# A change to a kernel

A Trainium2 kernel in raw Bass. Each change is traced through the code before it is run; then its result is given, and at the end why.

## The inputs

From the reference program:

~~~python
kernel_name = 'mk_gnn_resnorm_d1_gnn_r16_65e711'
~~~

The reference program's inputs, by name, type and shape:

~~~text
x: float32 [3125, 128]
src: int32 [100000]
dst: int32 [100000]
L0_gnn_ln1_g: float32 [2, 128]
L0_gnn_ln1_b: float32 [2, 128]
L0_gnn_Wl: float32 [2, 128, 256]
L0_gnn_bl: float32 [2, 256]
L0_gnn_Wr: float32 [2, 128, 256]
L0_gnn_br: float32 [2, 256]
L0_gnn_att: float32 [2, 2, 128]
L0_gnn_gat_b: float32 [2, 256]
L0_gnn_proj_W: float32 [2, 256, 128]
L0_gnn_proj_b: float32 [2, 128]
L0_gnn_ln2_g: float32 [2, 128]
L0_gnn_ln2_b: float32 [2, 128]
L0_gnn_W1: float32 [2, 128, 512]
L0_gnn_b1: float32 [2, 512]
L0_gnn_W2: float32 [2, 512, 128]
L0_gnn_b2: float32 [2, 128]
~~~

## The kernel

This version passes the check below. Parts that the changes do not touch are left out, as marked.

~~~python
from contextlib import ExitStack
import concourse.bass as bass
from concourse import mybir
F32 = mybir.dt.float32
BF16 = mybir.dt.bfloat16
I32 = mybir.dt.int32
I16 = mybir.dt.int16
ALU = mybir.AluOpType
ACT = mybir.ActivationFunctionType
AX = mybir.AxisListType.X
P = 128
N, D, H, L, MLP, E = 3125, 128, 2, 2, 512, 100000
HD = H * D
EPS = 1e-5
SLOPE = 0.2
K = 2
UE = K * P
NU = -(-E // UE)
UJ = -(-NU // P)
ULAST = E - (NU - 1) * UE
W = 32
S = 16
HW = H * W
NB = -(-N // W)
NT = -(-N // P)
NP = NT * P
M = 2
ROWS = 18
TILE = 16
NO = -(-(NU + 1) // M)
RING = 16
RELS = 4
TJ = -(-E // (P * P))
EFULL = (TJ - 1) * P * P
ETILES = (E - EFULL) // P
EREST = E - EFULL - ETILES * P
RC = D + 2
PAD = 1 << 13
BIG = 2.0 ** 100
TOP = 2.0 ** 96
SLOTS = 32
TRASH = SLOTS
DRIFT = 32
REST_ROWS = N - (NT - 1) * P
PIECES = -(-P // REST_ROWS)
LAST_WIN = (N - 1) // S - 1
LOST_SLOT = (LAST_WIN + 1) % SLOTS
LOST = (LAST_WIN - SLOTS + 1) // 8 + 1
CUBE = 0.044715
ROOT = 0.7978845608028654
UT = 5
assert NT % UT == 0 and N * UE == 8 * E and RING * 8 == P and K == 2 and RING % M == 0
def gnn(nc, x, src, dst, ln1_g, ln1_b, Wl, bl, Wr, br, att, gat_b, proj_W, proj_b, ln2_g, ln2_b, W1, b1,
        W2, b2, out):
    tables = [nc.dram_tensor(f"table{i}", (NP + P, H * RC), F32, kind="Internal").ap() for i in range(L)]
    xr_splits = [nc.dram_tensor(f"xr_split{i}", (3 * (NP + P), HD), BF16, kind="Internal").ap() for i in range(L)]
    x_mid = nc.dram_tensor("x_mid", (NP + P, D), F32, kind="Internal").ap()
    rel_d = nc.dram_tensor("rel_d", (UJ * P * UE,), I16, kind="Internal").ap()
    with ExitStack() as ctx:
        def sb(name, shape, dt):
            return ctx.enter_context(nc.sbuf_tensor(name, shape, dt))
# ... lines 62 to 69 left out
        sel = sb("sel", [P, H, 3, W], F32)
# ... lines 71 to 98 left out
        acc = sb("acc", [P, SLOTS + 1, D + 1], F32)
        psum_z = [ctx.enter_context(nc.psum_tensor(f"psum{i}", [P, 512], F32)) for i in range(8)]
        sems = []
        def end_phase():
            nums = sorted(q.num for q in sems)
            runs = [i for i in range(len(nums)) if i == 0 or nums[i] != nums[i - 1] + 1] + [len(nums)]
            for i, j in zip(runs, runs[1:]):
                nc.gpsimd.dma_reset(range(nums[i], nums[j - 1] + 1))
                nc.gpsimd.sem_clear(range(nums[i], nums[j - 1] + 1))
            nc.all_engine_barrier()
            sems.clear()
        names = [0]
        def scratch(build, *args):
            names[0] += 1
            with ExitStack() as inner:
                def sbi(name, shape, dt):
                    return inner.enter_context(nc.sbuf_tensor(f"{name}_{names[0]}", shape, dt))
                with ExitStack() as si:
                    def semi(name):
                        sems.append(si.enter_context(nc.semaphore(f"{name}_{names[0]}")))
                        return sems[-1]
                    build(nc, sbi, semi, psum_z, *args)
                    end_phase()
# ... lines 122 to 150 left out
def setup(nc, sb, sem, ps, g):
# ... lines 152 to 185 left out
    last = sb("last", [P, NU], F32)
# ... lines 187 to 210 left out
    NFULL = N // P
    FU = NU // P
    LISTS = 16 * 8
    with nc.Block() as block:
# ... lines 215 to 242 left out
            def const(ins):
                n[0] += 1
                ins.then_inc(consts, 1)
                pool.wait_ge(consts, n[0])
# ... lines 247 to 275 left out
        CONSTS = 15 + K * H
        @block.vector
        def _(v):
            n = [0]
            def link(ins):
                n[0] += 1
                ins.then_inc(chain, 1)
                v.wait_ge(chain, n[0])
# ... lines 284 to 362 left out
            for j in range(2 * TJ):
                v.wait_ge(turned, j + 1)
                to = src_t[:, j, :] if j < TJ else dst_t[:, (j - TJ) * P:(j - TJ) * P + P]
                v.tensor_copy(to, ps[3 + j % 2][:, 0:P]).then_inc(copied, 1)
            v.wait_ge(copied, 2 * TJ)
# ... lines 368 to 373 left out
        def _(act):
            act.wait_ge(averaged, 1)
            def tick(k, at, turn):
                i = at(0)
                hold(act, squared, i)
                act.activation(ps[7][:, 0:D], tile(xs, i), ACT.Square, bias=g["neg_mean"][:, bass.ds(i, 1)],
                               accum_out=g["var"][:, bass.ds(i, 1)]).then_inc(squared, 1)
            tiles(act, tick, 0, 0)
            act.wait_ge(squared, NT)
        @block.tensor
        def _(pe):
# ... lines 385 to 394 left out
            for j in range(2 * TJ):
                if j >= 2:
                    pe.wait_ge(copied, j - 1)
                pe.transpose(ps[3 + j % 2][:, 0:P], src_f[:, j, :] if j < TJ else dst_df[:, j - TJ, :],
                             g["ident"][:, :]).then_inc(turned, 1)
def hold(eng, semaphore, value, gate=None):
    if isinstance(value, int) and value <= 0:
        return
    eng.wait_ge(semaphore, value)
    if gate is not None:
        eng.sem_inc(gate)
def tiles(eng, tick, lo, tail):
    for k in range(2 * UT):
        tick(k % UT, lambda c, k=k: k + c, k // UT)
    with eng.Fori(2, NT // UT) as g:
        r = {c: eng.snap(g * UT + c) for c in range(lo, UT + 1)}
        for k in range(UT):
            tick(k, lambda c, k=k: r[k + c], g)
    for k in range(tail):
        tick(k, lambda c, k=k: NT + k + c, NT // UT)
def has(i, lag):
    return not isinstance(i, int) or 0 <= i - lag < NT
def tile(ap, i):
    return ap[:, bass.ds(i, 1), :].rearrange("p a d -> p (a d)")
def row_bc(ap, n):
    return ap.unsqueeze(2).to_broadcast([ap.shape[0], ap.shape[1], n])
def load_weights(sp, w, given, layer, first, others):
    l1 = slice(layer, layer + 1)
    def column(i, name):
        return w["gcol"][:, i:i + 1], given[name][l1].rearrange("l f -> f l")
    for done, loads in (
        (first, [
# ... lines 427 to 449 left out
def project_nodes(nc, sb, sem, ps, wts, given, s):
# ... lines 451 to 479 left out
    FIRST, OTHERS = 16 * 8, 16 * (9 + 17)
    bank_t = [0, 1, 2, 0, 1]
    bank_p = [3, 4, 5, 3, 4]
    with nc.Block() as block:
        @block.sync
        def _(sp):
            load_weights(sp, w, given, 0, weights_in, others_in)
            load_weights(sp, wts[1], given, 1, others_in, others_in)
            def tick(k, at, turn):
                i = at(0)
                if has(i, 3):
                    hold(sp, row_ready, at(-2), gate)
                    sp.dma_start(s["tables"][0][bass.ds(at(-3) * P, P), :],
                                 row[:, (k - 3) % UT, :, :].rearrange("p h c -> p (h c)")
                                 ).then_inc(row_out[(k - 3) % UT], 16)
                if has(i, 5):
                    hold(sp, split_ready, at(-4), gate)
                    sp.dma_start(s["xr_splits"][0][bass.ds(at(-5) * (3 * P), 3 * P), :
                                               ].rearrange("(n q) c -> n (q c)", q=3),
                                 split[:, k, :, :].rearrange("p q c -> p (q c)")).then_inc(split_out[k], 16)
# ... lines 500 to 523 left out
        def _(v):
            n = [0]
            def link(ins):
                n[0] += 1
                ins.then_inc(chain, 1)
                v.wait_ge(chain, n[0])
# ... lines 530 to 533 left out
            def tick(k, at, turn):
                i = at(0)
                if has(i, 0):
                    hold(v, xn_turned, at(-4))
                    v.tensor_scalar(xn[:, k, :], tile(xs, i), neg_mean[:, bass.ds(i, 1)], rstd[:, bass.ds(i, 1)],
                                    ALU.add, ALU.mult).then_inc(xn_ready, 1)
                if has(i, 2):
                    kk = (k - 2) % UT
                    pp = ps[bank_p[kk]]
                    hold(v, proj_ready, at(-1))
                    hold(v, row_out[kk], (turn if k >= 2 else turn - 1) * 16)
                    v.tensor_tensor(row[:, kk, :, 0:D], pp[:, 0:HD].rearrange("p (h d) -> p h d", h=H),
                                    w["blr"][:, 0:HD].rearrange("p (h d) -> p h d", h=H), ALU.add
# ... lines 547 to 564 left out
        def _(act):
# ... lines 566 to 568 left out
            def tick(k, at, turn):
# ... lines 570 to 575 left out
                if has(i, 3):
                    kk = (k - 3) % UT
                    hold(act, proj_read, at(-2))
                    hold(act, split_out[kk], (turn if k >= 3 else turn - 1) * 16)
                    act.copy(split[:, kk, 0, :], xrf[:, kk, :]).then_inc(hi_ready, 1)
                if has(i, 4):
                    kk = (k - 4) % UT
                    hold(act, rest_ready, at(-3))
                    act.copy(split[:, kk, 1, :], rest[:, kk, :]).then_inc(mid_ready, 1)
            tiles(act, tick, -4, 4)
        @block.tensor
        def _(pe):
            pe.wait_ge(weights_in, FIRST)
            def tick(k, at, turn):
                i = at(0)
                if has(i, 0):
                    hold(pe, xn_ready, at(1))
                    hold(pe, h_ready, at(-1))
                    pe.transpose(ps[bank_t[k]][:, 0:P], xn[:, k, :], s["ident"][:, :]).then_inc(xn_turned, 1)
                if has(i, 1):
                    kk = (k - 1) % UT
                    hold(pe, h_ready, at(0))
                    hold(pe, proj_read, at(-2))
                    pe.matmul(ps[bank_p[kk]][:, :], hT[:, kk, :], w["wlr"][:, :], start=True, stop=True
                              ).then_inc(proj_ready, 1)
            tiles(pe, tick, -2, 1)
def begin_layer(nc, sb, sem, ps, s, layer):
    state = sem("state")
    moved = sem("moved")
    with nc.Block() as block:
        @block.gpsimd
        def _(pool):
            pool.memset(s["step"][:, :], 0.0).then_inc(state, 1)
            pool.memset(s["count"][:, :], 0.0).then_inc(state, 1)
            pool.tensor_copy(s["win_col"][:, :], s["win_col0"][:, :]).then_inc(state, 1)
            pool.tensor_copy(s["row_no"][:, :], s["row_no0"][:, :]).then_inc(state, 1)
            pool.tensor_copy(s["at_x"][:, :], s["at_x0"][:, :]).then_inc(state, 1)
            pool.tensor_copy(s["at_s"][:, :], s["at_s0"][:, :]).then_inc(state, 1)
            pool.tensor_copy(s["at_a"][:, :], s["at_a0"][:, :]).then_inc(state, 1)
            pool.wait_ge(state, 7)
        @block.vector
        def _(v):
            v.memset(s["fresh"][:, 0:1], TOP).then_inc(moved, 1)
            v.memset(s["acc"][:, 0, :], 0.0).then_inc(moved, 1)
            v.tensor_scalar(s["tab_x"][:, :], s["at_x0"][:, :], 3.0 * S, None, ALU.mult).then_inc(moved, 1)
            v.tensor_copy(s["tab_a"][:, :], s["at_a0"][:, :]).then_inc(moved, 1)
            v.tensor_copy(s["tab_s"][:, :], s["tab_s0"][:, :]).then_inc(moved, 1)
            v.wait_ge(state, 7)
            set_dests(v, s, layer, moved, make_dests(v, s, layer, moved, 5))
def make_dests(v, s, layer, moved, n):
    valid = s["valid"][:, :]
    v.tensor_scalar(valid, s["tile_no"][:, :], 8.0, 8.0, ALU.mult, ALU.add).then_inc(moved, 1)
    v.wait_ge(moved, n + 1)
    v.tensor_scalar(valid, valid, s["count"][:, :], s["gen"][0:1, :], ALU.is_equal, ALU.subtract).then_inc(moved, 1)
    v.wait_ge(moved, n + 2)
    v.tensor_scalar(valid, valid, 1.0, 1.0, ALU.add, ALU.min).then_inc(moved, 1)
    v.wait_ge(moved, n + 3)
    n += 3
    for q in range(PIECES if layer == L - 1 else 1):
        d = s["dest"][:, q, :]
        v.tensor_scalar(d, s["tile_no"][:, :], float(P), float(REST_ROWS * q - lost_row(layer)), ALU.mult, ALU.add
                        ).then_inc(moved, 1)
        v.wait_ge(moved, n + 1)
        v.tensor_tensor(d, d, valid, ALU.mult).then_inc(moved, 1)
        n += 2
    return n
def set_dests(v, s, layer, moved, n):
    v.wait_ge(moved, n)
    for q in range(PIECES if layer == L - 1 else 1):
        v.tensor_scalar(s["tab_d"][:, q, :], s["dest"][:, q, :], float(lost_row(layer)), None, ALU.add
                        ).then_inc(moved, 1)
        n += 1
    v.wait_ge(moved, n)
def lost_row(layer):
    return (NT - 1) * P if layer == L - 1 else NP
def of_step(w):
    return [u for u in range(w * M, w * M + M) if 0 <= u < NU]
def behind(w):
    return [u for u in range(w * M - 1, w * M + M - 1) if 0 <= u < NU]
def behind_of(u):
    return (u + 1) // M
def node_step(t):
    return min(behind_of(t * TILE + 20), NO - 1) + 8
def edge_pass(nc, sb, sem, ps, wts, s, layer):
    last = layer == L - 1
    w, wn = wts[layer], wts[min(layer + 1, L - 1)]
    rows_in = [sem(f"rows_in{i}") for i in range(ROWS)]
    xr_in = [sem(f"xr_in{i}") for i in range(4 * M)]
    rel_in = [sem(f"rel_in{i}") for i in range(RING // RELS)]
    oh_ready = sem("oh_ready")
    z_ready = sem("z_ready")
    lz_ready = sem("lz_ready")
    diff_ready = sem("diff_ready")
    base_ready = sem("base_ready")
    score_ready = sem("score_ready")
    held = sem("held")
    low_ready = sem("low_ready")
    low2_ready = sem("low2_ready")
    both_ready = sem("both_ready")
    run_ready = sem("run_ready")
    next_ready = sem("next_ready")
    max_ready = sem("max_ready")
    carried = sem("carried")
    ex_ready = sem("ex_ready")
    ex_turned = sem("ex_turned")
    wgt_ready = sem("wgt_ready")
    sums_ready = sem("sums_ready")
    added = sem("added")
    half_added = sem("half_added")
    cleared = sem("cleared")
    begun = sem("begun")
    moved = sem("moved")
    listed = sem("listed")
    xo_in = [sem(f"xo_in{i}") for i in range(2)]
    staged = sem("staged")
    comb_ready = sem("comb_ready")
    den_ready = sem("den_ready")
    inv_ready = sem("inv_ready")
    an_ready = sem("an_ready")
    an_turned = sem("an_turned")
    gt_ready = sem("gt_ready")
    proj_ready = sem("proj_ready")
# ... lines 698 to 713 left out
    down_ready = sem("down_ready")
    z2_ready = sem("z2_ready")
    x2_ready = sem("x2_ready")
    mean1_ready = sem("mean1_ready")
# ... lines 718 to 720 left out
    xn1_ready = sem("xn1_ready")
    if last:
        x0_in = [sem(f"x0_in{i}") for i in range(2)]
        xe_ready = sem("xe_ready")
        y_out = [sem(f"y_out{i}") for i in range(2)]
    else:
        x2_out = [sem(f"x2_out{i}") for i in range(2)]
        ones_set = sem("ones_set")
        xn1_turned = sem("xn1_turned")
        h1_ready = sem("h1_ready")
        next_proj = sem("next_proj")
        row_made = sem("row_made")
        xrf_ready = sem("xrf_ready")
        row_ready = sem("row_ready")
        hi_ready = sem("hi_ready")
        rest_ready = sem("rest_ready")
        mid_ready = sem("mid_ready")
        split_ready = sem("split_ready")
        row_out = [sem(f"row_out{i}") for i in range(2)]
        split_out = [sem(f"split_out{i}") for i in range(2)]
    rows = sb("rows", [P, ROWS, K, H, RC], F32)
    relb = sb("relb", [3 * W, RING, UE], I16)
    oh = sb("oh", [3 * W, 2 * M, UE], BF16)
    xrw = sb("xrw", [3 * W, 4 * M, HD], BF16)
    lz = sb("lz", [P, M, H * UE], F32)
    diff = sb("diff", [P, RING * K, HW], BF16)
    base = sb("base", [P, 2 * M, K * H, W], F32)
    hold_s = sb("hold_s", [P, 4 * M, P], F32)
    low = sb("low", [P, M], F32)
    low2 = sb("low2", [HW, M], F32)
    both = sb("both", [HW, M], F32)
    nxt = sb("nxt", [HW, M], F32)
    peak = sb("peak", [P, 4 * M], F32)
    ex = sb("ex", [P, 2 * M, P], F32)
    wgt = sb("wgt", [P, 2 * M, K * HW], F32)
    hop = sb("hop", [1, NU], F32)
    ci = sb("ci", [1, 1], I32)
    cf = sb("cf", [1, 1], F32)
    tf = sb("tf", [1, NT + 1], F32)
    nm, acc = s["nm"], s["acc"]
    def two(name, shape, dt=F32):
        return [sb(f"{name}{i}", [P] + shape, dt) for i in range(2)]
    xo = two("xo", [D])
    stg = sb("stg", [P, 9, D + 1], F32)
    rden = two("rden", [H, 1])
    an = two("an", [H, D])
    gT = two("gT", [H, P])
    y1 = sb("y1", [P, D], F32)
    x1 = two("x1", [D])
    sums = sb("sums", [P, 4], F32)
    mean = sb("mean", [P, 4], F32)
    var = sb("var", [P, 4], F32)
    std = sb("std", [P, 4], F32)
    rstd = sb("rstd", [P, 4], F32)
    junk1 = sb("junk1", [P, D], F32)
    junk2 = sb("junk2", [P, D], F32)
    xn2 = two("xn2", [D])
    h2 = two("h2", [P])
    am = two("am", [MLP])
    am2 = sb("am2", [P, MLP], F32)
    arg = two("arg", [MLP])
    ge = two("ge", [MLP // P, P])
    y2 = sb("y2", [P, D], F32)
    x2 = two("x2", [D])
    xn1 = two("xn1", [D])
    if last:
        x0 = two("x0", [D])
        xe = two("xe", [D])
    else:
        xe = x2
        h1 = two("h1", [P])
        row = two("row", [H, RC])
        dots = sb("dots", [P, H, D], F32)
        xrf = two("xrf", [HD])
        rest = two("rest", [HD])
        split = two("split", [3, HD], BF16)
    HALF = RING // 2
    STEPS = NO + 7
    END = node_step(NT - 1) + 19
    def scores(g):
        return ps[2 + g % 2]
    def bank(t):
        return ps[6 + t % 2] if t < NT - 1 else ps[0]
    def col2(t):
        return 0 if t % 2 == 0 else 2
    def col1(t):
        return 3 if t % 2 == 0 else 1
    def nodes(i, at):
        return [t for t in range(NT) if node_step(t) + at == i]
    def place(u):
        return u % (4 * M)
    with nc.Block() as block:
        @block.gpsimd
        def _(pool):
            for u in range(NU):
                if u >= 2 * M and u % M == 0:
                    pool.wait_ge(z_ready, u - M)
                for t in range(K):
                    c = u * K + t
                    pool.indirect_dma_start(rows[:, u % ROWS, t, :, :].rearrange("p h c -> p (h c)"), None,
                                            s["tables"][layer][0:NP, :],
                                            bass.IndirectOffsetOnAxis(ap=s["src_t"][:, c // P, c % P:c % P + 1], axis=0)
                                            ).then_inc(rows_in[u % ROWS], 16)
            for k in range(ROWS):
                pool.wait_ge(rows_in[k], len(range(k, NU, ROWS)) * 16 * K)
        @block.sync
        def _(sp):
            def rels(i):
                n = min(RELS, NU - i)
                c = i % RING // RELS
                hold(sp, z_ready, i + RELS - RING)
                sp.dma_start(relb[:, RELS * c:RELS * c + n, :].rearrange("p k e -> p (k e)"),
                             s["rel_d"][i * UE:(i + n) * UE].partition_broadcast(3 * W)).then_inc(rel_in[c], 16)
            def ranges(i):
                for u in of_step(i):
                    x = sp.value_load(s["tab_x"][0:1, u:u + 1], min_val=0, max_val=3 * S * (NP // S - 2))
                    hold(sp, z_ready, u - 4 * M + 1)
                    sp.dma_start(xrw[:, place(u), :], s["xr_splits"][layer][bass.ds(x, 3 * W), :]
                                 ).then_inc(xr_in[place(u)], 16)
            rels(0)
# ... lines 841 to 843 left out
            for i in range(END):
# ... lines 845 to 848 left out
                for t in nodes(i, -2):
                    hold(sp, x1_ready, t - 1)
                    n = N - t * P if t == NT - 1 and layer == 0 else P
                    old = s["x"] if layer == 0 else s["x_mid"]
                    sp.dma_start(xo[t % 2][0:n, :], old[t * P:t * P + n, :]).then_inc(xo_in[t % 2], 16)
                if last:
                    for t in nodes(i, 4):
                        hold(sp, xe_ready, t - 1)
                        n = N - t * P if t == NT - 1 else P
                        sp.dma_start(x0[t % 2][0:n, :], s["x"][t * P:t * P + n, :]).then_inc(x0_in[t % 2], 16)
                    for t in nodes(i, 13):
                        sp.wait_ge(xn1_ready, t + 1)
                        if t == NT - 1:
                            for c in range(2):
                                sp.wait_ge(y_out[c], 16 * PIECES * len(range(c, NT - 1, 2)))
                        for q in range(1 if t == NT - 1 else PIECES):
                            n = min(REST_ROWS, P - q * REST_ROWS)
                            to = sp.value_load(s["tab_d"][0:1, q, t:t + 1], min_val=0, max_val=N - n)
                            sp.dma_start(s["out"][bass.ds(to, n), :], xn1[t % 2][q * REST_ROWS:q * REST_ROWS + n, :]
                                         ).then_inc(y_out[t % 2], 16)
                else:
                    for t in nodes(i, 11):
                        to = sp.value_load(s["tab_d"][0:1, 0, t:t + 1], min_val=0, max_val=NP)
                        sp.wait_ge(x2_ready, t + 1)
                        sp.dma_start(s["x_mid"][bass.ds(to, P), :], x2[t % 2][:, :]).then_inc(x2_out[t % 2], 16)
                    for t in nodes(i, 16):
                        to = sp.value_load(s["tab_d"][0:1, 0, t:t + 1], min_val=0, max_val=NP)
                        sp.wait_ge(row_ready, t + 1)
                        sp.dma_start(s["tables"][layer + 1][bass.ds(to, P), :],
                                     row[t % 2][:, :, :].rearrange("p h c -> p (h c)")).then_inc(row_out[t % 2], 16)
                    for t in nodes(i, 18):
                        to = sp.value_load(s["tab_d"][0:1, 0, t:t + 1], min_val=0, max_val=NP)
                        sp.wait_ge(split_ready, t + 1)
                        sp.dma_start(s["xr_splits"][layer + 1][bass.ds(to * 3, 3 * P), :
                                                               ].rearrange("(n q) c -> n (q c)", q=3),
                                     split[t % 2][:, :, :].rearrange("p q c -> p (q c)")).then_inc(split_out[t % 2], 16)
# ... lines 885 to 889 left out
            for c in range(2):
                n = len(range(c, NT, 2))
                sp.wait_ge(xo_in[c], 16 * n)
                if last:
                    sp.wait_ge(x0_in[c], 16 * n)
                    sp.wait_ge(y_out[c], 16 * (PIECES * n - (PIECES - 1 if c == (NT - 1) % 2 else 0)))
                else:
                    sp.wait_ge(x2_out[c], 16 * n)
                    sp.wait_ge(row_out[c], 16 * n)
                    sp.wait_ge(split_out[c], 16 * n)
        @block.tensor
        def _(pe):
            def score(u):
                g = u // M
                out = scores(g)[:, u % M * P:u % M * P + P]
                pe.wait_ge(lz_ready, u + 1)
                if u % M == 0:
                    pe.wait_ge(base_ready, g + 1)
# ... lines 908 to 917 left out
                    m.then_inc(score_ready, 1)
            def project(u):
                z = ps[u % M]
                pe.wait_ge(rows_in[u % ROWS], (u // ROWS + 1) * (16 * K))
                pe.wait_ge(xr_in[place(u)], (u // (4 * M) + 1) * 16)
                pe.wait_ge(oh_ready, u // M + 1)
                hold(pe, lz_ready, u - M + 1)
                for h in range(H):
                    for t in range(K):
                        o = h * UE + t * P
                        pe.matmul(z[:, o:o + P], rows[:, u % ROWS, t, h, 0:D], s["ident"][:, :], is_transpose=True,
                                  start=(h == 0 and t == 0), stop=False, skip_group_check=True)
                for h in range(H):
                    m = pe.matmul(z[:, h * UE:h * UE + UE], xrw[:, place(u), h * D:h * D + D], oh[:, u % (2 * M), :],
                                  start=False, stop=(h == H - 1), skip_group_check=True)
                m.then_inc(z_ready, 1)
            def node_work(i):
                for t in nodes(i, 1):
                    pe.wait_ge(an_ready, t + 1)
                    for h in range(H):
                        m = pe.transpose(bank(t)[:, h * P:h * P + P], an[t % 2][:, h, :], s["ident"][:, :])
                    m.then_inc(an_turned, 1)
                for t in nodes(i, 2):
                    pe.wait_ge(gt_ready, t + 1)
                    for h in range(H):
                        m = pe.matmul(bank(t)[:, 0:D], gT[t % 2][:, h, :], w["pw"][:, h, :], start=(h == 0),
                                      stop=(h == H - 1))
                    m.then_inc(proj_ready, 1)
                for t in nodes(i, 6):
                    pe.wait_ge(h2_ready, t + 1)
                    for c in range(MLP // P):
                        m = pe.matmul(bank(t)[:, c * P:c * P + P], w["w1"][:, c * P:c * P + P], h2[t % 2][:, :],
                                      start=True, stop=True)
                    m.then_inc(up_ready, 1)
                for t in nodes(i, 14):
                    if not last:
                        pe.wait_ge(h1_ready, t + 1)
                        pe.matmul(bank(t)[:, :], h1[t % 2][:, :], wn["wlr"][:, :], start=True, stop=True
                                  ).then_inc(next_proj, 1)
                for t in nodes(i, 0):
                    pe.wait_ge(staged, t + 1)
                    if t < NT - 1:
                        hold(pe, z2_ready if last else xrf_ready, t - 1)
                    else:
                        pe.wait_ge(lz_ready, NU)
                    for h in range(H):
                        for c in range(3):
                            for m in range(P // W):
                                mm = pe.matmul(bank(t)[m * W:m * W + W, h * (D + 1):h * (D + 1) + D + 1],
                                               s["sel"][:, h, c, :], stg[:, 2 * m + c, :], start=(c == 0),
                                               stop=(c == 2), skip_group_check=True)
                    mm.then_inc(comb_ready, 1)
            for i in range(END):
                for t in nodes(i, 5):
                    pe.wait_ge(xn2_ready, t + 1)
                    pe.transpose(bank(t)[:, 0:P], xn2[t % 2][:, :], s["ident"][:, :]).then_inc(xn2_turned, 1)
                for t in nodes(i, 13):
                    if not last:
                        pe.wait_ge(xn1_ready, t + 1)
                        pe.transpose(bank(t)[:, 0:P], xn1[t % 2][:, :], s["ident"][:, :]).then_inc(xn1_turned, 1)
                for t in nodes(i, 9):
                    pe.wait_ge(gelu_ready, t + 1)
                    for c in range(MLP // P):
                        m = pe.matmul(bank(t)[:, 0:D], ge[t % 2][:, c, :], w["w2"][:, c, :], start=(c == 0),
                                      stop=(c == MLP // P - 1))
                    m.then_inc(down_ready, 1)
                old = behind(i - 6)
                if old:
                    pe.wait_ge(wgt_ready, i - 5)
                    hold(pe, added, i - 6)
                    for u in old:
                        c = (u + 1) % M * (D + 1)
                        for t in range(K):
                            for h in range(H):
                                o = t * HW + h * W
                                m = pe.matmul(ps[5][o:o + W, c:c + D + 1], wgt[:, (u + 1) % (2 * M), o:o + W],
                                              rows[:, u % ROWS, t, h, 0:D + 1], start=True, stop=True)
                    m.then_inc(sums_ready, 1)
                for j in range(M):
                    if (i - 1) * M + j in of_step(i - 1):
                        score((i - 1) * M + j)
                    if j == M - 1:
                        node_work(i)
                    if i * M + j in of_step(i):
                        project(i * M + j)
                    old = behind(i - 4)
                    if j == 0 and old:
                        pe.wait_ge(ex_ready, i - 3)
                        hold(pe, wgt_ready, i - 4)
                        for u in old:
                            c = (u + 1) % M * P
# ... lines 1009 to 1011 left out
        def _(act):
            def relu(u):
                act.wait_ge(z_ready, u + 1)
                hold(act, score_ready, u // M)
                act.activation(lz[:, u % M, :], ps[u % M][:, :], ACT.Relu).then_inc(lz_ready, 1)
            for i in range(END):
                new = of_step(i - 1)
# ... lines 1019 to 1021 left out
                if old:
# ... lines 1023 to 1025 left out
                    o = (old[0] + 1) % (2 * M)
                    act.copy(wgt[:, o:o + n, :].rearrange("p u c -> p (u c)"), ps[4][:, c * P:(c + n) * P]
                             ).then_inc(wgt_ready, 1)
                for u in new[1:]:
# ... lines 1030 to 1035 left out
                for t in nodes(i, 14):
                    if not last:
                        act.wait_ge(xn1_turned, t + 1)
                        hold(act, next_proj, t - 1)
# ... lines 1040 to 1056 left out
                    act.activation(std[:, c:c + 2], var[:, c:c + 2], ACT.Sqrt, bias=s["eps_t"][:, 0:1], scale=1.0 / D
                                   ).then_inc(std2_ready, 1)
                elif first:
                    c = col2(first[0])
                    act.activation(std[:, c:c + 1], var[:, c:c + 1], ACT.Sqrt, bias=s["eps_t"][:, 0:1], scale=1.0 / D
                                   ).then_inc(std2_ready, 1)
                elif second:
                    c = col1(second[0])
                    act.activation(std[:, c:c + 1], var[:, c:c + 1], ACT.Sqrt, bias=s["eps_t"][:, 0:1], scale=1.0 / D
                                   ).then_inc(std1_ready, 1)
                for t in nodes(i, 8):
                    act.wait_ge(arg_ready, t + 1)
                    act.activation(arg[t % 2][:, :], arg[t % 2][:, :], ACT.Tanh, scale=ROOT).then_inc(tanh_ready, 1)
                for t in nodes(i, 7):
                    act.wait_ge(up_ready, t + 1)
                    hold(act, gelu_ready, t - 1)
                    for c in range(MLP // P):
                        m = act.activation(am[t % 2][:, c * P:c * P + P], bank(t)[:, c * P:c * P + P], ACT.Identity,
                                           bias=w["b1_col"][:, c:c + 1])
                    m.then_inc(a_ready, 1)
                    act.wait_ge(a_ready, t + 1)
                    hold(act, arg_ready, t)
                    act.activation(am2[:, :], am[t % 2][:, :], ACT.Square).then_inc(sq_ready, 1)
                new = of_step(i - 2)
                if new:
                    o = place(new[0])
                    n = len(new)
                    act.wait_ge(score_ready, i - 1)
                    hold(act, ex_ready, i - 4)
                    act.copy(hold_s[:, o:o + n, :].rearrange("p u c -> p (u c)"), scores(i - 2)[:, 0:n * P]
                             ).then_inc(held, 1)
                old = behind(i - 3)
                for u in old:
                    act.wait_ge(max_ready, i - 2)
                    hold(act, ex_turned, i - 4)
                    m = act.activation(ex[:, (u + 1) % (2 * M), :], hold_s[:, place(u), :], ACT.Exp,
                                       bias=peak[:, place(u + 1):place(u + 1) + 1], scale=-1.0)
                if old:
                    m.then_inc(ex_ready, 1)
                for t in nodes(i, 0):
                    act.wait_ge(added, min(behind_of(t * TILE + 20), NO - 1) + 1)
                    hold(act, comb_ready, t)
                    o = act.value_load(s["tab_s"][0:1, t:t + 1], min_val=0, max_val=SLOTS - 8)
                    act.copy(stg[:, 0:8, :].rearrange("p a c -> p (a c)"),
                             acc[:, bass.ds(o, 8), :].rearrange("p a c -> p (a c)"))
                    o = act.value_load(s["tab_s"][0:1, t + 1:t + 2], min_val=0, max_val=SLOTS - 8)
                    act.copy(stg[:, 8, :], acc[:, bass.ds(o, 1), :].rearrange("p a c -> p (a c)")).then_inc(staged, 1)
                for t in nodes(i, 10):
                    act.wait_ge(mean1_ready, t + 1)
                    hold(act, var1_ready, t)
                    c = col1(t)
                    act.activation(junk1[:, :], xe[t % 2][:, :], ACT.Square, bias=mean[:, c:c + 1],
                                   accum_out=var[:, c:c + 1]).then_inc(var1_ready, 1)
                for t in nodes(i, 3):
                    act.wait_ge(mean2_ready, t + 1)
                    hold(act, var2_ready, t)
                    c = col2(t)
                    act.activation(junk2[:, :], x1[t % 2][:, :], ACT.Square, bias=mean[:, c:c + 1],
                                   accum_out=var[:, c:c + 1]).then_inc(var2_ready, 1)
                if not last:
                    for t in nodes(i, 15):
                        act.wait_ge(xrf_ready, t + 1)
                        hold(act, split_out[t % 2], t // 2 * 16)
                        act.copy(split[t % 2][:, 0, :], xrf[t % 2][:, :]).then_inc(hi_ready, 1)
                    for t in nodes(i, 16):
                        act.wait_ge(rest_ready, t + 1)
                        act.copy(split[t % 2][:, 1, :], rest[t % 2][:, :]).then_inc(mid_ready, 1)
        @block.vector
        def _(v):
            def one_hot(i):
                for u in of_step(i):
                    if u % RELS == 0 or u == of_step(i)[0]:
                        v.wait_ge(rel_in[u % RING // RELS], (u // RING + 1) * 16)
                    m = v.tensor_scalar(oh[:, u % (2 * M), :], relb[:, u % RING, :], s["win_col"][0:3 * W, 0:1], None,
                                        ALU.is_equal)
                m.then_inc(oh_ready, 1)
            def differ(c):
                o = c % 2 * HALF
                n = min(HALF, NU - c * HALF)
                v.tensor_tensor(diff[:, o * K:(o + n) * K, :],
                                s["row_no"][:, :].unsqueeze(1).to_broadcast([P, n * K, HW]),
                                row_bc(s["cyc_t"][:, c * HALF * K:(c * HALF + n) * K], HW), ALU.not_equal
                                ).then_inc(diff_ready, 1)
            def lowest(b):
                new = of_step(b)
                n, o = len(new), place(new[0])
                c = b % 8 * M + 1
                f = s["fresh"][0:HW, b * M:b * M + M] if b < NO - 1 else s["fresh"][0:HW, NU + 1 - M:NU + 1]
                v.wait_ge(held, b + 1)
                hold(v, both_ready, b)
                if n < M:
                    v.memset(low[:, n:M], TOP).then_inc(low_ready, 1)
                v.tensor_reduce(low[:, 0:n], hold_s[:, o:o + n, :], AX, ALU.min).then_inc(low_ready, 2 if n == M else 1)
                v.wait_ge(low_ready, 2 * b + 2)
                v.tensor_copy(low2[:, :], low[HW:P, :]).then_inc(low2_ready, 1)
                v.wait_ge(low2_ready, b + 1)
                v.tensor_tensor(both[:, :], low[0:HW, :], low2[:, :], ALU.min).then_inc(both_ready, 1)
                v.wait_ge(both_ready, b + 1)
                if c == 1:
                    v.wait_ge(carried, b // 8 + 1)
                v.tensor_tensor_scan(nm[:, c:c + M], f, both[:, :], nm[:, c - 1:c], ALU.max, ALU.min
                                     ).then_inc(run_ready, 1)
                v.wait_ge(run_ready, b + 1)
# ... lines 1160 to 1166 left out
                for t in range(K):
                    m = v.tensor_tensor(peak[t * HW:t * HW + HW, o:o + M], nxt[:, :], nm[:, c - 1:c - 1 + M], ALU.min)
                m.then_inc(max_ready, 1)
            def bases(i):
# ... lines 1171 to 1183 left out
            def next_pass():
                v.wait_ge(added, NO)
                v.scalar_tensor_tensor(hop[:, :], s["at_s"][:, :], float(TRASH), s["at_a"][:, :], ALU.add, ALU.subtract
                                       ).then_inc(moved, 1)
# ... lines 1188 to 1190 left out
                v.scalar_tensor_tensor(s["at_a"][:, :], hop[:, :], s["gen"][0:1, :], s["at_a"][:, :], ALU.mult, ALU.add
                                       ).then_inc(moved, 1)
                v.tensor_scalar(s["at_x"][:, :], s["at_x"][:, :], s["step"][0:1, :], float(NP // S - 2), ALU.add, ALU.min
                                ).then_inc(moved, 1)
                v.tensor_scalar(s["at_s"][:, :], s["at_s"][:, :], s["step"][0:1, :], None, ALU.add).then_inc(moved, 1)
# ... lines 1196 to 1220 left out
                v.tensor_scalar(tf[:, :], tf[:, :], s["step"][0:1, :], 0.5, ALU.mult, ALU.mult).then_inc(moved, 1)
                return make_dests(v, s, layer, moved, 19)
            v.tensor_copy(nm[:, 0:1], nm[:, (NU - 1) // M % 8 * M + (NU - 1) % M + 1:
                                         (NU - 1) // M % 8 * M + (NU - 1) % M + 2]).then_inc(carried, 1)
            b, halves = [0], [0]
            if not last:
                for i in range(2):
                    v.memset(row[i][:, :, D:D + 1], 1.0).then_inc(ones_set, 1)
            if layer == 0:
                v.memset(xo[(NT - 1) % 2][:, :], 0.0).then_inc(begun, 1)
            if last:
                v.memset(x0[(NT - 1) % 2][:, :], 0.0).then_inc(begun, 1)
            v.wait_ge(carried, 1)
# ... lines 1234 to 1236 left out
            for i in range(END):
                for u in behind(i - 7):
                    j = v.value_load(s["tab_a"][0:1, u:u + 1], min_val=0, max_val=TRASH)
                    v.wait_ge(sums_ready, i - 6)
                    hold(v, added, i - 7)
                    a = acc[:, bass.ds(j, 1), :].rearrange("p a c -> p (a c)")
                    c = (u + 1) % M * (D + 1)
                    m = v.scalar_tensor_tensor(a, a, s["keep"][:, u:u + 1], ps[5][:, c:c + D + 1], ALU.mult, ALU.add)
                    if u == behind(i - 7)[-1]:
                        m.then_inc(added, 1)
                    else:
                        halves[0] += 1
                        m.then_inc(half_added, 1)
                        v.wait_ge(half_added, halves[0])
                for t in nodes(i, 1):
                    c = bank(t)[:, 0:H * (D + 1)].rearrange("p (h c) -> p h c", h=H)
                    v.wait_ge(comb_ready, t + 1)
                    v.tensor_scalar(rden[t % 2][:, :, :], c[:, :, D:D + 1], 1e-16, None, ALU.add).then_inc(den_ready, 1)
                    v.wait_ge(den_ready, t + 1)
# ... lines 1256 to 1271 left out
                for t in nodes(i, 10):
                    c = col1(t)
                    v.wait_ge(down_ready, t + 1)
                    v.scalar_tensor_tensor(y2[:, :], bank(t)[:, 0:D], 0.5, w["b2_row"][:, :], ALU.mult, ALU.add
                                           ).then_inc(z2_ready, 1)
                    v.wait_ge(z2_ready, t + 1)
                    if last:
                        v.tensor_tensor(x2[t % 2][:, :], y2[:, :], x1[t % 2][:, :], ALU.add).then_inc(x2_ready, 1)
                        v.wait_ge(x2_ready, t + 1)
# ... lines 1281 to 1284 left out
                        v.wait_ge(xe_ready, t + 1)
                    else:
                        hold(v, x2_out[t % 2], t // 2 * 16)
                        hold(v, xn1_ready, t - 1)
# ... lines 1289 to 1292 left out
                for t in nodes(i, 15):
                    if not last:
                        v.wait_ge(next_proj, t + 1)
                        hold(v, row_out[t % 2], t // 2 * 16)
# ... lines 1297 to 1300 left out
                        v.tensor_tensor(xrf[t % 2][:, :], bank(t)[:, HD:2 * HD], wn["blr"][:, HD:2 * HD], ALU.add
                                        ).then_inc(xrf_ready, 1)
                        v.wait_ge(row_made, t + 1)
                        for h in range(H):
# ... lines 1305 to 1320 left out
                if first:
                    t = first[0]
                    c = col2(t)
                    n = 2 if second else 1
                    v.wait_ge(std2_ready, t + 1)
                    v.reciprocal(rstd[:, c:c + n], std[:, c:c + n]).then_inc(rstd2_ready, 1)
# ... lines 1327 to 1330 left out
                for t in second:
                    c = col1(t)
                    if not first:
# ... lines 1334 to 1336 left out
                        v.wait_ge(rstd1_ready, b[0])
                    if last:
                        hold(v, y_out[t % 2], t // 2 * (16 * PIECES))
                    else:
                        hold(v, xn1_turned, t - 1)
                    v.tensor_scalar(xn1[t % 2][:, :], xe[t % 2][:, :], mean[:, c:c + 1], rstd[:, c:c + 1], ALU.add,
# ... lines 1343 to 1349 left out
                for t in nodes(i, 8):
                    v.wait_ge(tanh_ready, t + 1)
                    hold(v, down_ready, t - 1)
                    v.scalar_tensor_tensor(ge[t % 2][:, :, :].rearrange("p c n -> p (c n)"), arg[t % 2][:, :], 1.0,
                                           am[t % 2][:, :], ALU.add, ALU.mult).then_inc(gelu_ready, 1)
                if not last:
                    for t in nodes(i, 16):
                        v.wait_ge(hi_ready, t + 1)
# ... lines 1358 to 1363 left out
                if i == node_step(LOST - 1) + 1:
                    a = acc[:, LOST_SLOT:LOST_SLOT + 2, :].rearrange("p a c -> p (a c)")
                    v.wait_ge(staged, LOST)
                    v.tensor_scalar(a, a, s["gen"][:, 0:1], None, ALU.mult).then_inc(cleared, 1)
                    v.wait_ge(cleared, 1)
                if i == STEPS + 1:
                    tables_moved = next_pass()
            v.wait_ge(listed, 1)
            v.wait_ge(staged, NT)
            v.tensor_tensor(s["tab_s"][:, :], tf[:, :], s["tab_s0"][:, :], ALU.add).then_inc(moved, 1)
            set_dests(v, s, layer, moved, tables_moved + 1)
_INS = ['x', 'src', 'dst', 'L0_gnn_ln1_g', 'L0_gnn_ln1_b', 'L0_gnn_Wl', 'L0_gnn_bl', 'L0_gnn_Wr', 'L0_gnn_br',
        'L0_gnn_att', 'L0_gnn_gat_b', 'L0_gnn_proj_W', 'L0_gnn_proj_b', 'L0_gnn_ln2_g', 'L0_gnn_ln2_b', 'L0_gnn_W1',
        'L0_gnn_b1', 'L0_gnn_W2', 'L0_gnn_b2']
_OUTS = [((N, D), 'float32')]
def kernel(**inputs):
# ... lines 1380 to 1385 left out
    for name in _INS:
        a = _np.ascontiguousarray(inputs[name])
        arrays[f"in_{name}_dram"] = a
        args.append(nc.dram_tensor(f"in_{name}_dram", a.shape, _mybir.dt.from_np(a.dtype), kind="ExternalInput").ap())
    for i, (shape, dtype) in enumerate(_OUTS):
        dt = _mybir.dt.from_np(_np.dtype(dtype))
        args.append(nc.dram_tensor(f"out_{i}_dram", shape, dt, kind="ExternalOutput").ap())
    gnn(nc, *args)
    r = _run(nc, [arrays], core_ids=[0])
    got = tuple(r.results[0][f"out_{i}_dram"] for i in range(len(_OUTS)))
    return got[0]
~~~

## The check

Each version is built for the chip and then run in the instruction-level simulator with its race detector on. The run must end, and the outputs must be finite and agree with the reference within bounds. A version can fail by a data race, a semaphore race, a deadlock, NaN or inf, wrong values, a read of memory that it has not written, or a refusal by the build. The simulator fills memory that was never written with NaN and refuses most reads of bytes that still belong to an earlier tile.

## Change 1, to the kernel above

~~~diff
--- before.py
+++ after.py
@@ -655,7 +655,7 @@
 def behind_of(u):
     return (u + 1) // M
 def node_step(t):
-    return min(behind_of(t * TILE + 20), NO - 1) + 8
+    return min(behind_of(t * TILE + 20), NO - 1) + 9
 def edge_pass(nc, sb, sem, ps, wts, s, layer):
     last = layer == L - 1
     w, wn = wts[layer], wts[min(layer + 1, L - 1)]
@@ -954,19 +954,20 @@
                         pe.wait_ge(h1_ready, t + 1)
                         pe.matmul(bank(t)[:, :], h1[t % 2][:, :], wn["wlr"][:, :], start=True, stop=True
                                   ).then_inc(next_proj, 1)
-                for t in nodes(i, 0):
-                    pe.wait_ge(staged, t + 1)
-                    if t < NT - 1:
-                        hold(pe, z2_ready if last else xrf_ready, t - 1)
-                    else:
-                        pe.wait_ge(lz_ready, NU)
-                    for h in range(H):
-                        for c in range(3):
-                            for m in range(P // W):
+                for h, tl in [(0, nodes(i, -1)), (1, nodes(i, 0))]:
+                    for t in tl:
+                        pe.wait_ge(staged, t + 1)
+                        if t < NT - 1:
+                            hold(pe, z2_ready if last else xrf_ready, t - 1)
+                        else:
+                            pe.wait_ge(lz_ready, NU)
+                        for m in range(P // W):
+                            for c in range(3):
                                 mm = pe.matmul(bank(t)[m * W:m * W + W, h * (D + 1):h * (D + 1) + D + 1],
                                                s["sel"][:, h, c, :], stg[:, 2 * m + c, :], start=(c == 0),
                                                stop=(c == 2), skip_group_check=True)
-                    mm.then_inc(comb_ready, 1)
+                        if h == H - 1:
+                            mm.then_inc(comb_ready, 1)
             for i in range(END):
                 for t in nodes(i, 5):
                     pe.wait_ge(xn2_ready, t + 1)
@@ -1093,7 +1094,7 @@
                                        bias=peak[:, place(u + 1):place(u + 1) + 1], scale=-1.0)
                 if old:
                     m.then_inc(ex_ready, 1)
-                for t in nodes(i, 0):
+                for t in nodes(i, -2):
                     act.wait_ge(added, min(behind_of(t * TILE + 20), NO - 1) + 1)
                     hold(act, comb_ready, t)
                     o = act.value_load(s["tab_s"][0:1, t:t + 1], min_val=0, max_val=SLOTS - 8)
~~~

### Trace

1. The diff, hunk by hunk.
 - `node_step` goes from `+ 8` to `+ 9`. It moves every `nodes(i, at)` on all engines, plus `END` and the step of the `acc` clear.
 - PE combine: one pass over both heads at `nodes(i, 0)` becomes head 0 at `nodes(i, -1)` and head 1 at `nodes(i, 0)`. The `m` and `c` loops are swapped, and `comb_ready` is incremented only after head 1. It touches `bank(t)` (ps[6], ps[7], or ps[0] for the last tile), `sel`, `stg`, and the semaphores `staged`, `comb_ready`, `z2_ready`/`xrf_ready` and `lz_ready`.
 - ACT staging moves from `nodes(i, 0)` to `nodes(i, -2)`. It touches `acc`, `stg`, `tab_s`, `added`, `comb_ready` and `staged`.

2. Constants. NU = ceil(100000/256) = 391, NO = ceil(392/2) = 196, NT = 25. With B(t) = min((16t+21)//2, 195), `node_step(t)` = B+9:
 - t=0: 10+9 = 19.
 - t=1: 18+9 = 27.
 - t=12: (213)//2 = 106, giving 115.
 - t=22: 373//2 = 186, giving 195.
 - t=23: 389//2 = 194, giving 203.
 - t=24: 405//2 = 202, capped to 195, giving 204.
 The spacing is 8 except between t=23 and t=24, where it is 1. END = 204+19 = 223.

3. Staging against the sums. ACT stages tile t at step B+7 and waits `added` >= B+1. In DVE step i, `behind(i - 7)` brings `added` to i-6, so B+1 arrives in DVE step B+7. It is the first item of that step and waits `sums_ready` B+1, which PE gives at step B+6. For t=0, ACT step 17 waits `added` 11; DVE step 17 does `behind(10)` = units 19 and 20 after `sums_ready` 11 from PE step 16. Does ACT now wait on something behind itself? PE step 16 waits `wgt_ready` 11, and the wait before the ACT copy is in left-out lines, but the copy sits at the head of an ACT step, ahead of staging. The wait value is unchanged, so the contents of `acc` at staging are covered by the same number of units. No cycle shows here.

4. Swapped loops and the split across steps. Each output slice (m, h) now gets c=0 with `start=True`, then c=1 and c=2, before the next slice starts. By the Trainium skill's PSUM page, a start clears written-bits over bank and quadrant but leaves data alone. Head 1's start therefore clears bits over head 0's finished columns 0 to 128, and no later matmul accumulates there. The values of head 0 stay until DVE reads after `comb_ready`, at `nodes(i, 1)`.

5. Bank reuse one step earlier relative to the tile two back. Take t=12, whose head 0 is at PE step 114, bank ps[6]. Tile 10 has node_step 99, and its last DVE read of the bank in layer 0 is at 99+15 = 114. PE does `hold(pe, xrf_ready, 11)`, met by tile 10's `xrf` write in DVE step 114. That DVE item waits `next_proj` 11, issued by PE at step 113 (at 14), which is ahead of the hold. The `xrf` instruction is in DVE order after the `row` section, whose lines are partly left out. In layer 1, `z2_ready` 11 comes at 99+10 = 109. The order is semaphore-backed for the printed reads.

6. `stg` has a single buffer. Writer: ACT at node_step-2, under `hold(act, comb_ready, t)`. Readers: both PE passes under `pe.wait_ge(staged, t + 1)`. For t=1, ACT step 25 holds `comb_ready` 1, given by PE at step 19. For t=12, ACT step 113 holds 12, given at PE step 107 by tile 11. The copy cannot overwrite `stg` between the two head passes, because `comb_ready` rises only after head 1. On safety this is sound; what about liveness when the spacing is 1?

7. The last pair, in layer 0 already.
 - ACT step 201: `nodes(201, -2)` = [23]. It holds `comb_ready` 23 (tile 22, PE step 195), waits `added` 195, stages, and `staged` = 24.
 - PE step 202: head 0 with `nodes(202, -1)` = [23] and head 1 with `nodes(202, 0)` = []. It waits `staged` 24 and `xrf_ready` 22. Tile 21 has node_step 178+9 = 187, so its `xrf` is in DVE step 202, after `next_proj` from PE step 201. Head 0 of tile 23 is issued, with no increment.
 - ACT step 202: `nodes(202, -2)` = [24]. `act.wait_ge(added, 196)` is met after DVE step 202 (`behind(195)`). Then `hold(act, comb_ready, 24)` needs 24 increments, that is tiles 0 to 23.
 - PE step 203: the list is `[(0, nodes(i, -1)), (1, nodes(i, 0))]` = [(0, [24]), (1, [23])]. The first entry executes first: `pe.wait_ge(staged, t + 1)` with t=24 waits for `staged` 25.
 - The 24th `comb_ready` increment belongs to the second entry, head 1 of tile 23, which follows in the same PE stream.

8. Is there another source for either side? `staged` is incremented only by the ACT copy into `stg[:, 8, :]`, once per tile; the 25th is behind the hold on `comb_ready` 24. `comb_ready` is incremented only at `if h == H - 1`, and the 24th is behind PE's wait for `staged` 25. Each engine's stream takes its waits in program order, so neither is bypassed. The cycle is ACT (`comb_ready` >= 24) to PE (`staged` >= 25) and back, on any schedule.

9. Did the earlier code have this shape? Before, tile 23's both heads ran at PE step 202 with its increment, and tile 24's at 203, with staging at ACT 202 and 203. The increment always preceded the next tile's wait. The cycle arises from the head split together with the spacing of 1.

10. Remaining places. The clear of `acc` moves to `node_step(20) + 1` = 180 and still waits `staged` 21, met at ACT step 177. `next_pass` at `STEPS + 1` = 204 lies beyond the stall. Tile 24's bank is ps[0] after `lz_ready` NU, and that wait comes after the `staged` wait that never ends. `y_out`, `x2_out` and the DMA lags move with `node_step` uniformly. Tiles 0 to 22 are at least 8 apart, so head 1 of tile t-1 is always issued long before head 0 of tile t; no earlier fault shows in the printed lines. The left-out parts of `bases`, `lowest` and `next_pass` do not touch `staged` or `comb_ready` in any printed form, and a further increment there would contradict the counts of the other tiles.

11. Weighing. Operands are the same as before and legal, and no new memory is used. The one certain fault is the wait cycle at PE step 203 in the first layer: PE waits for tile 24's staging before issuing head 1 of tile 23, while ACT waits for exactly that head's `comb_ready`. The forecast is that the run stops there with the engines waiting for ever.

Verdict before the run: it deadlocks (chance of passing: 2 in 100).

### Result

The version deadlocked.

~~~text
DeadlockException: Deadlock detected!
simulate(): machine quiescent with 5 timeline(s) still parked — deadlock:
  Core 0: ACT waits for PE, PE waits for ACT.
  The program has branches, so an instruction said to be still to come may never run.
  Core 0: ACT is stuck at I-27051 (TensorLoad, kernel.py:1100): comb_ready_4 (Sem204) is 23 and must be >= 24. PE I-12193 (Matmult, kernel.py:966) adds 1 on each pass of its loop, and PE is stuck in that loop at I-21852; 24 more instructions would add to it.
  Core 0: PE is stuck at I-21852 (EventSemaphore, just before kernel.py:966): staged_4 (Sem203) is 24 and must be >= 25. ACT I-22240 (TensorCopy, kernel.py:1104) adds 1 on each pass of its loop, and ACT is stuck in that loop at I-27051; 24 more instructions would add to it.
  Core 0: DVE is stuck at I-40964 (EventSemaphore, just before kernel.py:1354): tanh_ready_4 (Sem225) is 22 and must be >= 23. ACT I-22469 (Activation, kernel.py:1070) adds 1 on each pass of its loop, and ACT is stuck in that loop at I-27051; 24 more instructions would add to it.
  Core 0: SP is stuck at I-81315 (FusedRegOps, just before kernel.py:882): split_ready_4 (Sem247) is 21 and must be >= 22. DVE I-29318 (TensorTensor, kernel.py:1363) adds 1 on each pass of its loop, and DVE is stuck in that loop at I-40964; 24 more instructions would add to it.
  ... the rest is left out
~~~

## Trying a fix

Steps 7 and 8 found this fault. ACT I-27051 holds `comb_ready_4`, 23 of 24; PE I-21852 waits `staged_4`, 24 of 25. Only PE's list order puts tile 24's head 0 before tile 23's head 1. The message is cut after SP.

~~~diff
--- before.py
+++ after.py
@@ -955,5 +955,5 @@
                         pe.matmul(bank(t)[:, :], h1[t % 2][:, :], wn["wlr"][:, :], start=True, stop=True
                                   ).then_inc(next_proj, 1)
-                for h, tl in [(0, nodes(i, -1)), (1, nodes(i, 0))]:
+                for h, tl in [(1, nodes(i, 0)), (0, nodes(i, -1))]:
                     for t in tl:
                         pe.wait_ge(staged, t + 1)
~~~

At PE step 203 tile 23's head 1 now raises `comb_ready` to 24 first; ACT step 202 then stages tile 24, and PE's wait for `staged` 25 ends. Printed PE work earlier in that step has no tile or unit left to wait for. `stg` stays guarded, and other tiles never pair in one step. Left-out waits and the second layer, not reached before, are the remaining risk, a small one. Chance of passing: 92 in 100.

The patched version passed the check.

The patched version passed in the simulator, with both layers run to the end; it was not run on a chip. The swap cures the fault: the 24th increment no longer stands behind the wait for tile 24. Head split, loop order and early staging all stay. Staging of tile 24 still waits for tile 23's head 1, as every tile's staging waits for the head 1 of the tile before, because `stg` is single.

## Why change 1 failed

Each engine's stream meets its own waits in program order, so an increment that frees a buffer, where the buffer's next filling waits for it, has to stand ahead of any wait on that filling in the same stream. The rule comes from the code and the message. In the passing kernel both heads of a tile and their increment ran in one PE step, ahead of the next tile's wait. A chip would hang too. The Trainium skill's page on debugging hangs names unsatisfiable semaphore waits as a cause.

The trace in hindsight. The forecast before the first run was right. Step 7 decided it, and step 8 closed the cycle by showing that each semaphore has one source. Steps 3, 5 and 10 touched left-out lines and said so. The first result settles that nothing stalled for good before this point. The bank reuse of step 5 and the cleared bits of step 4 also stand in the patched version, which passed the simulator in both layers; that run settles nothing about a chip.

To carry over. When one tile's work is split over pipeline steps while its staging buffer is freed only by the last part, check the two closest tiles in the schedule that share the buffer, here the capped last pair, for a wait on the later tile's filling placed ahead of the freeing increment in the same stream.
